# Top-k attention pipeline: third counting pass interleaved with score evacuation on ScalarE, and the VectorE head steps regrouped around the period boundary

A Trainium2 kernel in raw Bass, reviewed for correctness before it was run.

## The reference

~~~python
import numpy as np
import jax
import jax.numpy as jnp
def _softmax(x, axis=-1):
    return jax.nn.softmax(x, axis=axis)
def _gelu(x):
    return jax.nn.gelu(x, approximate=True)
def _silu(x):
    return jax.nn.silu(x)
def _sigmoid(x):
    return jax.nn.sigmoid(x)
def _layernorm(x, axis=-1, eps=1e-05):
    m = jnp.mean(x, axis=axis, keepdims=True)
    v = jnp.var(x, axis=axis, keepdims=True)
    return (x - m) / jnp.sqrt(v + eps)
def _scatter_add(tgt, idx, src, axis=0):
    return tgt.at[idx].add(src)
def _segment_sum(src, seg, n):
    return jax.ops.segment_sum(src, seg, n)
kernel_name = 'mk_prb_d1_jaxref_r8_91d995'
def setup_inputs(seed: int=0):
    np.random.seed(seed)
    _w = jnp.asarray
    def _L0_attn_setup():
        import jax, jax.numpy as jnp
        import numpy as np
        EMBED_DIM = 128
        HEADS = 16
        HEAD_DIM = EMBED_DIM // HEADS
        TOP_K_RATIO = 0.7
        NEG_FILL = -10000.0
        key = jax.random.key(seed)
        ks = jax.random.split(key, 5)
        B, T, E = (2, 256, EMBED_DIM)
        x = jax.random.normal(ks[0], (B, T, E), dtype=jnp.float32)
        s1 = 1.0 / np.sqrt(E)
        qkv_w = jax.random.uniform(ks[1], (3 * E, E), jnp.float32, -s1, s1)
        qkv_b = jax.random.uniform(ks[2], (3 * E,), jnp.float32, -s1, s1)
        out_w = jax.random.uniform(ks[3], (E, E), jnp.float32, -s1, s1)
        out_b = jax.random.uniform(ks[4], (E,), jnp.float32, -s1, s1)
        return {'x': x, 'qkv_w': qkv_w, 'qkv_b': qkv_b, 'out_w': out_w, 'out_b': out_b}
    _L0_attn_in = _L0_attn_setup()
    def _L0_ffn_setup():
        import jax, jax.numpy as jnp
        import numpy as np
        DIM = 128
        DEPTH = 6
        HEADS = 16
        DIM_HEAD = 64
        WINDOW = 32
        INNER = HEADS * DIM_HEAD
        DIM_INNER = int(DIM * 4 * 2 / 3)
        QK_SCALE = 8.0
        def shift_tokens(t):
            a, s = jnp.split(t, 2, -1)
            s = jnp.pad(s, ((0, 0), (1, 0), (0, 0)))[:, :-1]
            return jnp.concatenate([a, s], -1)
        def l2norm(t):
            return t / jnp.maximum(jnp.linalg.norm(t, axis=-1, keepdims=True), 1e-12)
        def rotate_half(x):
            x1, x2 = jnp.split(x, 2, -1)
            return jnp.concatenate([-x2, x1], -1)
        def rotary_tables(n):
            half = jnp.arange(0, DIM_HEAD, 2, dtype=jnp.float32)
            inv_freq = 1.0 / 10000.0 ** (half / DIM_HEAD)
            t = jnp.arange(n, dtype=jnp.float32)
            freqs = t[:, None] * inv_freq[None, :]
            freqs = jnp.concatenate([freqs, freqs], -1)
            base_scale = (half + 0.4 * DIM_HEAD) / (1.4 * DIM_HEAD)
            power = (t - n // 2) / (WINDOW // 2)
            scale = base_scale[None, :] ** power[:, None]
            scale = jnp.concatenate([scale, scale], -1)
            return (freqs, scale)
        def local_attention(q, k, v):
            b, h, n, d = q.shape
            w = WINDOW
            nw = n // w
            bq = q.reshape(b, h, nw, w, d)
            bk = k.reshape(b, h, nw, w, d)
            bv = v.reshape(b, h, nw, w, d)
            def look(t):
                p = jnp.pad(t, ((0, 0), (0, 0), (1, 0), (0, 0), (0, 0)))
                return jnp.concatenate([p[:, :, :nw], p[:, :, 1:]], axis=3)
            bk2, bv2 = (look(bk), look(bv))
            seq = jnp.arange(n).reshape(nw, w)
            seq_p = jnp.pad(seq, ((1, 0), (0, 0)), constant_values=-1)
            jt = jnp.concatenate([seq_p[:nw], seq_p[1:]], axis=1)
            it = seq[:, :, None]
            jb = jt[:, None, :]
            mask = (it < jb) | (it > jb + w) | (jb == -1)
            sim = jnp.einsum('bhwie,bhwje->bhwij', bq, bk2) * QK_SCALE
            sim = jnp.where(mask, -jnp.finfo(sim.dtype).max, sim)
            attn = jax.nn.softmax(sim, -1)
            out = jnp.einsum('bhwij,bhwje->bhwie', attn, bv2)
            return out.reshape(b, h, n, d)
        def attn_layer(x, Wqkv, qs, ksc, Wo):
            b, n, _ = x.shape
            qkv = x @ Wqkv
            q, k, v = jnp.split(qkv, 3, -1)
            sh = lambda t: t.reshape(b, n, HEADS, DIM_HEAD).transpose(0, 2, 1, 3)
            q, k, v = (sh(q), sh(k), sh(v))
            q = l2norm(q) * qs
            k = l2norm(k) * ksc
            freqs, scale = rotary_tables(n)
            cos, sin = (jnp.cos(freqs), jnp.sin(freqs))
            q = q * cos * scale + rotate_half(q) * sin * scale
            inv = 1.0 / scale
            k = k * cos * inv + rotate_half(k) * sin * inv
            out = local_attention(q, k, v)
            out = out.transpose(0, 2, 1, 3).reshape(b, n, INNER)
            return out @ Wo
        def ffn_layer(x, g, bln, W1, b1, W2, b2):
            mu = x.mean(-1, keepdims=True)
            var = ((x - mu) ** 2).mean(-1, keepdims=True)
            xn = (x - mu) / jnp.sqrt(var + 1e-05) * g + bln
            hg = xn @ W1 + b1
            a, gate = jnp.split(hg, 2, -1)
            return a * jax.nn.gelu(gate, approximate=False) @ W2 + b2
        key = jax.random.key(seed)
        ks = jax.random.split(key, 8)
        B, N = (2, 256)
        init = lambda k, shape: jax.random.normal(k, shape, jnp.float32) * 0.02
        return {'x': jax.random.normal(ks[0], (B, N, DIM), jnp.float32), 'Wqkv': init(ks[1], (DEPTH, DIM, 3 * INNER)), 'q_scale': jnp.ones((DEPTH, DIM_HEAD), jnp.float32), 'k_scale': jnp.ones((DEPTH, DIM_HEAD), jnp.float32), 'Wo': init(ks[2], (DEPTH, INNER, DIM)), 'ln_g': jnp.ones((DEPTH, DIM), jnp.float32), 'ln_b': jnp.zeros((DEPTH, DIM), jnp.float32), 'W1': init(ks[3], (DEPTH, DIM, 2 * DIM_INNER)), 'b1': jnp.zeros((DEPTH, 2 * DIM_INNER), jnp.float32), 'W2': init(ks[4], (DEPTH, DIM_INNER, DIM)), 'b2': jnp.zeros((DEPTH, DIM), jnp.float32)}
    _L0_ffn_in = _L0_ffn_setup()
    _d = {'L0_attn_x': _L0_attn_in['x'], 'L0_attn_qkv_w': _L0_attn_in['qkv_w'], 'L0_attn_qkv_b': _L0_attn_in['qkv_b'], 'L0_attn_out_w': _L0_attn_in['out_w'], 'L0_attn_out_b': _L0_attn_in['out_b'], 'L0_ffn_Wqkv': _L0_ffn_in['Wqkv'], 'L0_ffn_q_scale': _L0_ffn_in['q_scale'], 'L0_ffn_k_scale': _L0_ffn_in['k_scale'], 'L0_ffn_Wo': _L0_ffn_in['Wo'], 'L0_ffn_ln_g': _L0_ffn_in['ln_g'], 'L0_ffn_ln_b': _L0_ffn_in['ln_b'], 'L0_ffn_W1': _L0_ffn_in['W1'], 'L0_ffn_b1': _L0_ffn_in['b1'], 'L0_ffn_W2': _L0_ffn_in['W2'], 'L0_ffn_b2': _L0_ffn_in['b2']}
    _x0 = _d['L0_attn_x']
    _d['L0_attn_x'] = jax.random.normal(jax.random.fold_in(jax.random.key(seed), 1), (2, 1024, 128), dtype=_x0.dtype)
    del _x0
    return _d
def reference(L0_attn_x, L0_attn_qkv_w, L0_attn_qkv_b, L0_attn_out_w, L0_attn_out_b, L0_ffn_Wqkv, L0_ffn_q_scale, L0_ffn_k_scale, L0_ffn_Wo, L0_ffn_ln_g, L0_ffn_ln_b, L0_ffn_W1, L0_ffn_b1, L0_ffn_W2, L0_ffn_b2):
    def _L0_attn_ref(x, qkv_w, qkv_b, out_w, out_b):
        import jax, jax.numpy as jnp
        import numpy as np
        EMBED_DIM = 128
        HEADS = 16
        HEAD_DIM = EMBED_DIM // HEADS
        TOP_K_RATIO = 0.7
        NEG_FILL = -10000.0
        B, T, E = x.shape
        H, D = (HEADS, HEAD_DIM)
        k_top = max(1, int(TOP_K_RATIO * T))
        qkv = x @ qkv_w.T + qkv_b
        q, k, v = jnp.split(qkv, 3, axis=-1)
        split = lambda t: t.reshape(B, T, H, D).transpose(0, 2, 1, 3)
        q, k, v = (split(q), split(k), split(v))
        scores = jnp.einsum('bhqd,bhkd->bhqk', q, k) * D ** (-0.5)
        topk_vals, topk_idx = jax.lax.top_k(scores, k_top)
        sparse = jnp.full_like(scores, NEG_FILL)
        bi = jnp.arange(B)[:, None, None, None]
        hi = jnp.arange(H)[None, :, None, None]
        ti = jnp.arange(T)[None, None, :, None]
        sparse = sparse.at[bi, hi, ti, topk_idx].set(topk_vals)
        attn = jax.nn.softmax(sparse, axis=-1)
        ctx = jnp.einsum('bhqk,bhkd->bhqd', attn, v)
        ctx = ctx.transpose(0, 2, 1, 3).reshape(B, T, E)
        return ctx @ out_w.T + out_b
    def _L0_ffn_ref(x, Wqkv, q_scale, k_scale, Wo, ln_g, ln_b, W1, b1, W2, b2):
        import jax, jax.numpy as jnp
        import numpy as np
        DIM = 128
        DEPTH = 6
        HEADS = 16
        DIM_HEAD = 64
        WINDOW = 32
        INNER = HEADS * DIM_HEAD
        DIM_INNER = int(DIM * 4 * 2 / 3)
        QK_SCALE = 8.0
        def shift_tokens(t):
            a, s = jnp.split(t, 2, -1)
            s = jnp.pad(s, ((0, 0), (1, 0), (0, 0)))[:, :-1]
            return jnp.concatenate([a, s], -1)
        def l2norm(t):
            return t / jnp.maximum(jnp.linalg.norm(t, axis=-1, keepdims=True), 1e-12)
        def rotate_half(x):
            x1, x2 = jnp.split(x, 2, -1)
            return jnp.concatenate([-x2, x1], -1)
        def rotary_tables(n):
            half = jnp.arange(0, DIM_HEAD, 2, dtype=jnp.float32)
            inv_freq = 1.0 / 10000.0 ** (half / DIM_HEAD)
            t = jnp.arange(n, dtype=jnp.float32)
            freqs = t[:, None] * inv_freq[None, :]
            freqs = jnp.concatenate([freqs, freqs], -1)
            base_scale = (half + 0.4 * DIM_HEAD) / (1.4 * DIM_HEAD)
            power = (t - n // 2) / (WINDOW // 2)
            scale = base_scale[None, :] ** power[:, None]
            scale = jnp.concatenate([scale, scale], -1)
            return (freqs, scale)
        def local_attention(q, k, v):
            b, h, n, d = q.shape
            w = WINDOW
            nw = n // w
            bq = q.reshape(b, h, nw, w, d)
            bk = k.reshape(b, h, nw, w, d)
            bv = v.reshape(b, h, nw, w, d)
            def look(t):
                p = jnp.pad(t, ((0, 0), (0, 0), (1, 0), (0, 0), (0, 0)))
                return jnp.concatenate([p[:, :, :nw], p[:, :, 1:]], axis=3)
            bk2, bv2 = (look(bk), look(bv))
            seq = jnp.arange(n).reshape(nw, w)
            seq_p = jnp.pad(seq, ((1, 0), (0, 0)), constant_values=-1)
            jt = jnp.concatenate([seq_p[:nw], seq_p[1:]], axis=1)
            it = seq[:, :, None]
            jb = jt[:, None, :]
            mask = (it < jb) | (it > jb + w) | (jb == -1)
            sim = jnp.einsum('bhwie,bhwje->bhwij', bq, bk2) * QK_SCALE
            sim = jnp.where(mask, -jnp.finfo(sim.dtype).max, sim)
            attn = jax.nn.softmax(sim, -1)
            out = jnp.einsum('bhwij,bhwje->bhwie', attn, bv2)
            return out.reshape(b, h, n, d)
        def attn_layer(x, Wqkv, qs, ksc, Wo):
            b, n, _ = x.shape
            qkv = x @ Wqkv
            q, k, v = jnp.split(qkv, 3, -1)
            sh = lambda t: t.reshape(b, n, HEADS, DIM_HEAD).transpose(0, 2, 1, 3)
            q, k, v = (sh(q), sh(k), sh(v))
            q = l2norm(q) * qs
            k = l2norm(k) * ksc
            freqs, scale = rotary_tables(n)
            cos, sin = (jnp.cos(freqs), jnp.sin(freqs))
            q = q * cos * scale + rotate_half(q) * sin * scale
            inv = 1.0 / scale
            k = k * cos * inv + rotate_half(k) * sin * inv
            out = local_attention(q, k, v)
            out = out.transpose(0, 2, 1, 3).reshape(b, n, INNER)
            return out @ Wo
        def ffn_layer(x, g, bln, W1, b1, W2, b2):
            mu = x.mean(-1, keepdims=True)
            var = ((x - mu) ** 2).mean(-1, keepdims=True)
            xn = (x - mu) / jnp.sqrt(var + 1e-05) * g + bln
            hg = xn @ W1 + b1
            a, gate = jnp.split(hg, 2, -1)
            return a * jax.nn.gelu(gate, approximate=False) @ W2 + b2
        for i in range(DEPTH):
            x = attn_layer(shift_tokens(x), Wqkv[i], q_scale[i], k_scale[i], Wo[i]) + x
            x = ffn_layer(shift_tokens(x), ln_g[i], ln_b[i], W1[i], b1[i], W2[i], b2[i]) + x
        return x
    x = L0_attn_x
    xn = _layernorm(x, axis=-1)
    x = x + _L0_attn_ref(xn, L0_attn_qkv_w, L0_attn_qkv_b, L0_attn_out_w, L0_attn_out_b) + _L0_ffn_ref(xn, L0_ffn_Wqkv, L0_ffn_q_scale, L0_ffn_k_scale, L0_ffn_Wo, L0_ffn_ln_g, L0_ffn_ln_b, L0_ffn_W1, L0_ffn_b1, L0_ffn_W2, L0_ffn_b2)
    return x
_drawn_inputs = setup_inputs
def setup_inputs(seed=0):
    import zlib
    import numpy as np
    out = dict(_drawn_inputs(seed))
    spreads = {'L0_ffn_q_scale': (1.0, 0.6),
     'L0_ffn_k_scale': (1.0, 0.6),
     'L0_ffn_ln_g': (1.0, 0.6),
     'L0_ffn_ln_b': (0.0, 0.8),
     'L0_ffn_b1': (0.0, 0.8),
     'L0_ffn_b2': (0.0, 0.1)}
    factors = {'L0_attn_qkv_w': 3.864,
     'L0_attn_qkv_b': 3.338,
     'L0_ffn_W1': 3.643,
     'L0_ffn_W2': 3.576,
     'L0_attn_out_b': 6.671}
    for name, (base, spread) in spreads.items():
        noise = np.random.default_rng([zlib.crc32(name.encode()), seed]).standard_normal(out[name].shape)
        drawn = base * np.exp(spread * noise) if base else spread * noise
        out[name] = jnp.asarray(drawn.astype(out[name].dtype))
    for name, factor in factors.items():
        out[name] = (out[name] * factor).astype(out[name].dtype)
    return out
~~~

## The kernel before

This version passed the check below.

Parts that the change does not touch are left out, as marked.

~~~python
from contextlib import ExitStack
import concourse.bass as bass
from concourse import mybir
F32 = mybir.dt.float32
BF16 = mybir.dt.bfloat16
I32 = mybir.dt.int32
ALU = mybir.AluOpType
ACT = mybir.ActivationFunctionType
AX = mybir.AxisListType
ds = bass.ds
SKIP_A = False
FORCE = []
SKIP_B = False
P = 128
BANK = 512
EPS = 1e-5
B, T = 2, 1024
TOK = B * T
TILES = TOK // P
HEADS, HD = 16, 8
K_TOP = int(0.7 * T)
FILL = -10000.0
GROUPS = B * HEADS
QT = T // P
HALF = QT // 2
KBLK = T // P
UNITS = GROUPS * QT
SC = 2.0 ** -40
EXP_SCALE = HD ** -0.5 / SC
Z = -0.5221
DENSITY = 0.3481
WINDOW = 8
SQRT_BITS = float(0x1fbd1df5)
NEXT_UP = 2.0 ** -24 * 1.0001
class Steps:
    def __init__(self, eng, sem, base=0):
        self.eng, self.sem, self.base, self.n = eng, sem, base, 0
# ... lines 38 to 42 left out
def front(nc, ctx, A, M):
    sb = lambda n, s, d=F32: ctx.enter_context(nc.sbuf_tensor(n, s, d))
    sem = lambda n: ctx.enter_context(nc.semaphore(n))
    ps = M["ps"]
    with ExitStack() as own:
        osb = lambda n, s, d=F32: own.enter_context(nc.sbuf_tensor(n, s, d))
# ... lines 49 to 71 left out
        G = TOK // BANK
# ... lines 73 to 146 left out
def topk_attention(nc, ctx, M):
    ps = M["ps"]
    sem = lambda n: ctx.enter_context(nc.semaphore(n))
# ... lines 150 to 161 left out
    s_pt = sem("probs_t_ready")
    s_h = sem("dve_head_steps")
    s_t = sem("dve_tail_steps")
    s_c = sem("dve_context_steps")
    s_pe, s_pv, s_cx = (M[n] for n in ("pt_out", "pv_done", "ctx_out"))
    with ExitStack() as own:
        sb = lambda n, s, d=F32: own.enter_context(nc.sbuf_tensor(n, s, d))
        S = sb("scores", [P, 2, QT, T])
        E = sb("exps", [P, QT, T])
        U = sb("signed", [P, 4, T])
        Y = sb("pushed", [P, 2, T])
        PT = sb("probs_t", [P, 2, KBLK, P])
        junk_a = sb("junk_act", [P, QT, T], BF16)
        junk_d = U[:].bitcast(BF16).rearrange("p a (b t) -> p (a b) t", b=2)
        qm = sb("q_masked", [P, 2, T])
        st = lambda n: sb(n, [P, 2, QT])
        tot, cnt, mx, nb = (st(n) for n in ("row_sum", "count", "row_max", "exp_bias"))
        pt = sb("points", [P, 2, 4, 2, QT])
        step, diff, diff2 = (sb(n, [P, 2, QT]) for n in ("step", "diff", "diff_far"))
        sig, tmp = sb("sigma", [P, QT]), sb("tmp", [P, QT])
        cross = sb("crossed", [P, 2, QT], I32)
        side, sgn, x, nud, idx, idx2 = (st(n) for n in ("side", "sgn", "signed_thr", "nudged", "idx", "idx_next"))
        thr, num, kth, nxt, bad, tmp2 = (st(n) for n in ("thr", "exact_num", "kth", "next_value", "bad", "off"))
        bn = sb("bn", [P, 2, QT, 6])
        top8 = sb("top8", [P, QT, 8])
        hit = sb("hit", [P, QT, 8])
        pick = sb("pick", [P, QT, 8])
        rden = sb("rden", [P, QT])
        def within(n):
            return not isinstance(n, int) or 0 <= n < GROUPS
        def scores(pe, n, g):
            b = n // HEADS
            pe.wait_ge(s_qm, n + 1)
            for j in range(QT):
                if not (isinstance(n, int) and 8 * n + j < 2):
                    pe.wait_ge(s_ev, QT * n + j - 1)
                for h in range(2):
                    mm = nc.tensor.matmul(ps[:, BANK * (2 * (j % 2) + h):BANK * (2 * (j % 2) + h + 1)],
                                          qm[:, g, P * j:P * (j + 1)],
                                          M["k_t"][:, ds(b * T + BANK * h, BANK)], start=True, stop=True)
                mm.then_inc(s_sc, 1)
        def probs_t(pe, n, j):
            pe.wait_ge(s_p, QT * n + j + 1)
            for h in range(2):
                pe.wait_ge(s_pe, 2 * QT * n + 2 * j + h + 1)
                for c in range(4):
                    mm = nc.tensor.transpose(ps[:, BANK * (4 + h) + P * c:BANK * (4 + h) + P * (c + 1)],
                                             E[:, j, P * (4 * h + c):P * (4 * h + c + 1)], M["ident"][:])
                mm.then_inc(s_pt, 1)
        def pv(pe, n, g, j):
            if j == 0:
                pe.wait_ge(s_vh, n + 1)
            if j == 0:
                pe.wait_ge(s_cx, n + 2)
            pe.wait_ge(s_pe, 2 * QT * n + 2 * j + 4)
            o = BANK * (6 + j // HALF) + 16 * (j % HALF)
            for c in range(KBLK):
                mm = nc.tensor.matmul(ps[:, o:o + HD + 1], PT[:, j % 2, c, :], M["vh"][:, g, c, :],
                                      start=(c == 0), stop=(c == KBLK - 1))
            mm.then_inc(s_pv, 1)
        def pe_tail(pe, n, g):
            probs_t(pe, n, 0)
            for j in range(QT):
                if j + 1 < QT:
                    probs_t(pe, n, j + 1)
                pv(pe, n, g, j)
        def evacuate(act, n, g):
            for j in range(QT):
                if not (isinstance(n, int) and n < 2):
                    act.wait_ge(s_p, QT * n - 2 * QT + j + 1)
                act.wait_ge(s_sc, QT * n + j + 1)
                nc.scalar.activation(S[:, g, j, :], ps[:, 2 * BANK * (j % 2):2 * BANK * (j % 2 + 1)], ACT.Identity,
                                     accum_out=tot[:, g, j:j + 1]).then_inc(s_ev, 1)
        def count(act, n, g, k, tiles):
            if tiles[0] == 0:
                act.wait_ge(s_nt, 4 * n + k + 1)
                if not (isinstance(n, int) and n + k == 0):
                    act.wait_ge(s_ct, 3 * n + k)
            for j in tiles:
                ins = nc.scalar.activation(junk_a[:, j, :], S[:, g, j, :], ACT.Sign, bias=pt[:, g, k, 0, j:j + 1],
                                           accum_out=cnt[:, g, j:j + 1])
            if tiles[-1] == QT - 1:
                ins.then_inc(s_ct, 1)
        def exps(act, n, g, j):
            act.wait_ge(s_mx, n + 1)
            nc.scalar.activation(E[:, j, :], S[:, g, j, :], ACT.Exp, bias=nb[:, g, j:j + 1],
                                 scale=EXP_SCALE).then_inc(s_ex, 1)
        def evacuate_t(act, n, j):
            act.wait_ge(s_pv, QT * n + j + 1)
            for h in range(2):
                act.wait_ge(s_pt, 2 * QT * n + 2 * j + h + 1)
                nc.scalar.activation(PT[:, j % 2, 4 * h:4 * h + 4, :], ps[:, BANK * (4 + h):BANK * (5 + h)],
                                     ACT.Identity).then_inc(s_pe, 1)
        def signed(act, n, g, tiles):
            for j in tiles:
                act.wait_ge(s_sg, n + 1)
                if not (isinstance(n, int) and n == 0 and j < 4):
                    act.wait_ge(s_yp, QT * n + j - 3)
                nc.scalar.activation(U[:, j % 4, :], S[:, g, j, :], ACT.Identity, scale=sgn[:, g, j:j + 1]).then_inc(s_u, 1)
        SIGN = 3
        BESIDE = (((0, 3),), ((0, 3),), ((0, 2), (SIGN, 2)), ((SIGN, 2), (1, 1)), ((1, 3), (SIGN, 2)),
                  ((1, 3), (SIGN, 2), (1, 1)), ((2, 3),), ((2, 5),))
        def act_period(act, n, g):
            done = [0, 0, 0, 0]
            for j in range(QT):
                if within(n - 1):
                    evacuate_t(act, n - 1, j)
                if within(n):
                    exps(act, n, g, j)
                for k, m in BESIDE[j]:
                    tiles = range(done[k], done[k] + m)
                    if k == SIGN and within(n):
                        signed(act, n, g, tiles)
                    if k != SIGN and within(n + 1):
                        count(act, n + 1, 1 - g, k, tiles)
                    done[k] += m
            if within(n + 2):
                evacuate(act, n + 2, g)
        V = nc.vector
        def first_threshold(dve, own_, n, g):
            for j in range(QT):
                dve.wait_ge(s_ev, QT * n + j + 1)
                ins = V.bn_stats(bn[:, g, j, :], S[:, g, j, 0:P])
            own_.did(ins)
            own_.wait()
            own_.did(V.tensor_tensor(sig[:], bn[:, g, :, 2], bn[:, g, :, 5], ALU.add))
            own_.wait()
            own_.did(V.tensor_scalar(sig[:].bitcast(I32), sig[:].bitcast(I32), 0.5,
                                     SQRT_BITS - 3.5 * 2 ** 23, ALU.mult, ALU.add))
            own_.wait()
            own_.did(V.tensor_scalar(tmp[:], sig[:], -Z, None, ALU.mult))
            own_.did(V.tensor_scalar(step[:, 0, :], sig[:], 1.0 / (2 * T * DENSITY), None, ALU.mult))
            own_.did(V.memset(step[:, 1, :], 1.0))
            own_.wait()
            V.scalar_tensor_tensor(out=pt[:, g, 0, 0, :], in0=tot[:, g, :], scalar=-1.0 / T, in1=tmp[:],
                                   op0=ALU.mult, op1=ALU.add).then_inc(s_nt, 1)
        def next_threshold(dve, own_, n, g, k):
            new, old = pt[:, g, k], pt[:, g, max(k - 1, 0)]
            dve.wait_ge(s_ct, 3 * n + k + 1)
            own_.did(V.tensor_scalar(pt[:, g, k, 1, :], cnt[:, g, :], float(T - 2 * K_TOP), None, ALU.add))
            own_.wait()
            if k > 0:
                own_.did(V.tensor_tensor(diff[:], new, old, ALU.subtract))
                own_.did(V.tensor_tensor(tmp[:], new[:, 1, :], old[:, 1, :], ALU.mult))
                own_.wait()
                own_.did(V.tensor_scalar(cross[:, k - 1, :], tmp[:], 0.0, None, ALU.is_lt))
                crossed = lambda c: cross[:, c, :].unsqueeze(1).to_broadcast([P, 2, QT])
                if k == 2:
                    own_.did(V.tensor_tensor(diff2[:], diff[:], step[:], ALU.add))
                    own_.wait()
                    dve.sem_inc(M["passed"], 1)
                    own_.did(V.copy_predicated(step[:], crossed(0), diff2[:]))
                own_.wait()
                dve.sem_inc(M["passed"], 1)
                own_.did(V.copy_predicated(step[:], crossed(k - 1), diff[:]))
                own_.wait()
            own_.did(V.reciprocal(tmp[:], step[:, 1, :]))
            own_.wait()
            own_.did(V.tensor_tensor(tmp[:], tmp[:], step[:, 0, :], ALU.mult))
            own_.wait()
            own_.did(V.tensor_tensor(tmp[:], tmp[:], pt[:, g, k, 1, :], ALU.mult))
            own_.wait()
            V.tensor_tensor(pt[:, g, k + 1, 0, :], pt[:, g, k, 0, :], tmp[:], ALU.subtract).then_inc(s_nt, 1)
        def row_max(dve, own_, n, g):
            for j in range(QT):
                ins = V.tensor_reduce(mx[:, g, j:j + 1], S[:, g, j, :], AX.X, ALU.max)
            own_.did(ins)
            own_.wait()
            V.tensor_scalar(nb[:, g, :], mx[:, g, :], -EXP_SCALE, None, ALU.mult).then_inc(s_mx, 1)
        def exact_count(dve, own_, n, g):
            c = slice(0, QT)
            own_.did(V.tensor_scalar(thr[:, g, c], pt[:, g, 3, 0, c], -1.0, None, ALU.mult))
            own_.wait()
            for j in range(QT):
                ins = V.tensor_scalar(junk_d[:, j, :], S[:, g, j, :], thr[:, g, j:j + 1], None, ALU.is_ge, ALU.add,
                                      accum_out=num[:, g, j:j + 1])
            own_.did(ins)
            own_.wait()
            own_.did(V.tensor_scalar(side[:, g, c], num[:, g, c], K_TOP - 0.5, None, ALU.is_ge))
            own_.wait()
# ... lines 342 to 369 left out
                both(pushed, 0)
            dve.wait_ge(s_yp, QT * n + 2 * batch + 2)
            dve.sem_inc(M["passed"], 1)
            both(largest, batch)
            own_.wait()
            if batch < QT // 2 - 1:
                both(pushed, batch + 1)
        def hits(g, at):
            return V.tensor_tensor(hit[:], M["iota8"][:].unsqueeze(1).to_broadcast([P, QT, 8]),
                                   at[:, g, :].unsqueeze(2).to_broadcast([P, QT, 8]), ALU.is_equal)
        def select(dve, own_, n, g):
            own_.did(hits(g, idx))
            own_.wait()
            own_.did(V.tensor_tensor(pick[:], hit[:], top8[:], ALU.mult))
            own_.wait()
            own_.did(V.tensor_reduce(kth[:, g, :], pick[:], AX.X, ALU.add))
            own_.wait()
            own_.did(V.tensor_tensor(thr[:, g, :], kth[:, g, :], sgn[:, g, :], ALU.mult))
            own_.wait()
        def flag_step(own_, n, g, step):
            bad_if = lambda value, bound, op: V.scalar_tensor_tensor(
                out=bad[:, g, :], in0=value[:, g, :], scalar=bound, in1=bad[:, g, :], op0=op, op1=ALU.add)
            if step == 0:
                own_.did(hits(g, idx2))
                own_.did(V.tensor_scalar(bad[:, g, :], tot[:, g, :], -(2.0 ** -2), None, ALU.is_lt))
            elif step == 1:
                own_.did(V.tensor_tensor(pick[:], hit[:], top8[:], ALU.mult))
                own_.did(V.tensor_tensor(tmp2[:, g, :], idx[:, g, :], side[:, g, :], ALU.subtract))
            elif step == 2:
                own_.did(V.tensor_reduce(nxt[:, g, :], pick[:], AX.X, ALU.add))
                own_.did(bad_if(tmp2, WINDOW - 1.5, ALU.is_gt))
            elif step == 3:
                own_.did(V.tensor_tensor(nxt[:, g, :], kth[:, g, :], nxt[:, g, :], ALU.is_equal))
                own_.did(bad_if(mx, 2.0 ** -13, ALU.is_gt))
            elif step == 4:
                own_.did(bad_if(nxt, 0.5, ALU.is_gt))
            elif step == 5:
                own_.did(bad_if(mx, 0.9 * FILL / EXP_SCALE, ALU.is_lt))
            elif step == 6:
                own_.did(V.scalar_tensor_tensor(out=M["flags"][:, ds(QT * n, QT)], in0=x[:, g, :],
                                                scalar=0.0, in1=bad[:, g, :], op0=ALU.is_equal, op1=ALU.add))
        def probs(dve, own_, n, g):
            for j in range(QT):
                flag_step(own_, n, g, j)
                dve.wait_ge(s_ex, QT * n + j + 1)
                V.scalar_tensor_tensor(out=E[:, j, :], in0=S[:, g, j, :], scalar=thr[:, g, j:j + 1], in1=E[:, j, :],
                                       op0=ALU.is_ge, op1=ALU.mult).then_inc(s_p, 1)
                own_.wait()
        def context(dve, own_, n):
            b, h = n // HEADS, n % HEADS
            dve.wait_ge(s_pv, 2 + QT * n + QT)
            out = ps[:, BANK * 6:BANK * 8].rearrange("p (x c) -> p x c", x=2)[:, :, 0:16 * HALF]
            out = out.rearrange("p x (j e) -> p x j e", e=16)
            den = rden[:].rearrange("p (x j) -> p x j", x=2)
            own_.did(V.tensor_scalar(den, out[:, :, :, HD], 1e-30, None, ALU.max))
            own_.wait()
            own_.did(V.reciprocal(rden[:], rden[:]))
            own_.wait()
            for xy in range(2):
                ins = V.tensor_tensor(M["ctx"][:, ds(b * QT + HALF * xy, HALF), ds(h * HD, HD)], out[:, xy, :, 0:HD],
                                      den[:, xy, :].unsqueeze(2).to_broadcast([P, HALF, HD]), ALU.mult)
            ins.then_inc(s_cx, 1)
        HEAD_STEPS = 6 + 4 + 8 + 10 + 1
        TAIL_STEPS = 10 + QT + 4 + 11
        def dve_period(dve, n, g):
            head = Steps(dve, s_h, HEAD_STEPS * (n + 1)) if within(n + 1) else None
            tail = Steps(dve, s_t, TAIL_STEPS * n) if within(n) else None
            late = Steps(dve, s_c, 2 * (n - 1)) if within(n - 1) else None
            H = lambda f, *a: f(dve, head, n + 1, 1 - g, *a) if head else None
            L = lambda f, *a: f(dve, tail, n, g, *a) if tail else None
            H(first_threshold)
            L(exact_count)
            L(near_values, 0)
            H(next_threshold, 0)
            L(near_values, 1)
            L(near_values, 2)
            L(near_values, 3)
            H(next_threshold, 1)
            L(select)
            L(probs)
            if late:
                context(dve, late, n - 1)
            H(next_threshold, 2)
            H(row_max)
            assert head is None or head.n == HEAD_STEPS, head.n
            assert tail is None or tail.n == TAIL_STEPS, tail.n
        with nc.Block() as block:
            @block.gpsimd
            def _(pool):
                def q_masked(n, g):
                    if not isinstance(n, int) or n > 1:
                        pool.wait_ge(s_sc, QT * n - QT)
                    nc.gpsimd.tensor_tensor(qm[:, g, :], M["q_t"][:, ds((n // HEADS) * T, T)],
                                            M["hmask"][:, ds(n % HEADS, 1)].to_broadcast([P, T]),
                                            ALU.mult).then_inc(s_qm, 1)
                def v_head(n, g):
                    if not isinstance(n, int) or n > 1:
                        pool.wait_ge(s_pv, QT * n - QT + 2)
                    nc.gpsimd.tensor_copy(M["vh"][:, g, :, 0:HD],
                                          M["v"][:, ds((n // HEADS) * QT, QT), ds((n % HEADS) * HD, HD)]).then_inc(s_vh, 1)
                q_masked(0, 0)
                q_masked(1, 1)
                v_head(0, 0)
                q_masked(2, 0)
                v_head(1, 1)
                with pool.Fori(1, GROUPS // 2 - 1) as i:
                    q_masked(2 * i + 1, 1)
                    v_head(2 * i, 0)
                    q_masked(2 * i + 2, 0)
                    v_head(2 * i + 1, 1)
                q_masked(GROUPS - 1, 1)
                v_head(GROUPS - 2, 0)
                v_head(GROUPS - 1, 1)
            def periods(Fori, period):
                for n in range(-2, 2):
                    period(n, n % 2)
                with Fori(0, GROUPS // 2 - 2) as i:
                    period(2 * i + 2, 0)
                    period(2 * i + 3, 1)
                for n in range(GROUPS - 2, GROUPS + 1):
                    period(n, n % 2)
            @block.tensor
            def _(pe):
                def period(n, g):
                    if within(n - 1):
                        pe_tail(pe, n - 1, 1 - g)
                    if within(n + 2):
                        scores(pe, n + 2, g)
                periods(pe.Fori, period)
            @block.scalar
            def _(act):
                periods(act.Fori, lambda n, g: act_period(act, n, g))
            @block.vector
            def _(dve):
                periods(dve.Fori, lambda n, g: dve_period(dve, n, g))
def repair(nc, M):
    ps = M["ps"]
    V = nc.vector
    DROP = T - K_TOP
    ROUNDS, AT = DROP // 8, DROP % 8
    FILL_SC = FILL / EXP_SCALE
    with ExitStack() as own:
        sb = lambda n, s, d=F32: own.enter_context(nc.sbuf_tensor(n, s, d))
        sem = lambda n: own.enter_context(nc.semaphore(n))
        marks, marked = sb("unit_marks", [1, UNITS], I32), sb("any_mark", [1, 1], I32)
        marks_f, marked_f = sb("unit_marks_f", [1, UNITS]), sb("any_mark_f", [1, 1])
        before, before_f = sb("marks_before", [1, UNITS], I32), sb("marks_before_f", [1, UNITS])
        qr, vr = sb("q_unit", [P, P]), sb("v_unit", [P, KBLK, HD + 1])
        S, W, X, E = (sb(n, [P, T]) for n in ("r_scores", "r_left", "r_sparse", "r_exps"))
# ... lines 519 to 533 left out
        DVE_STEPS = 2 + 2 * ROUNDS + 12
# ... lines 535 to 548 left out
        with nc.Block() as block:
# ... lines 550 to 596 left out
            def _(dve):
# ... lines 598 to 606 left out
                def work(u, k):
                    n, j = u // QT, u % QT
                    b, h = n // HEADS, n % HEADS
                    st = Steps(dve, s_d, DVE_STEPS * k)
                    def ready():
                        st.wait()
# ... lines 613 to 654 left out
                    V.tensor_scalar(M["ctx"][:, ds(b * QT + j, 1), ds(h * HD, HD)].rearrange("p a e -> p (a e)"),
                                    out[:, 0:HD], rden[:], None, ALU.mult).then_inc(s_done, 1)
                    assert st.n == DVE_STEPS, st.n
                units(dve, work)
DEPTH = 6
BH, BD = 16, 64
INNER = BH * BD
WIN = 32
PAIRS = BH // 2
DI = int(P * 4 * 2 / 3)
CH = [(0, P), (P, P), (2 * P, DI - 2 * P)]
QK_SCALE = 8.0
MASKED = -1e30
G = TOK // BANK
RSQRT_BITS = float(0x5f3759df)
QK = 2 * INNER
def local_transformer(nc, ctx, A, M):
    ps = M["ps"]
    sem = lambda n: ctx.enter_context(nc.semaphore(n))
    xa, xb = M["xa"], M["xb"]
    V = nc.vector
    with ExitStack() as own:
        sb = lambda n, s, d=F32: own.enter_context(nc.sbuf_tensor(n, s, d))
# ... lines 678 to 747 left out
        s_ge = sem("b_gelu")
        s_h = sem("b_hidden")
        s_o = sem("b_mlp_out")
        s_fo = sem("b_layer_done")
        tile_at = lambda t: (t // QT, (t % QT) * P)
        ring = lambda i: ps[:, BANK * (4 + i % 2):BANK * (5 + i % 2)]
        CREDIT = 12
        V_, CT_, PT_, TQ_, TK_ = "v", "ctx turned", "probs turned", "q turned", "k turned"
        USES = [(V_, 0), (V_, 1), (TQ_, 0), (TK_, 0)]
# ... lines 757 to 759 left out
        PLACE = {use: 2 * i for i, use in enumerate(USES)}
        FILLS = {use: 2 * i for i, use in enumerate(u for u in USES if u[0] != V_)}
        def steady(table, step, what, t):
            return table[what, t] if isinstance(t, int) else table[what, 5] + step * (t - 5)
        def emptied(l, what, t, i):
            return 160 * l + steady(PLACE, 10, what, t) + i + 1 + CREDIT
# ... lines 766 to 781 left out
        EARLY = range(G - 1)
        LATE = G - 1
        norm_bank = lambda g: cols(ps, g if g < LATE else 4)
        def within(t):
            return not isinstance(t, int) or 0 <= t < TILES
        with nc.Block() as block:
            @block.sync
            def _(sp):
                sp.dma_start(rot[:], A["b_rot"]).then_inc(s_fix, 16)
                sp.dma_start(mask[:], A["b_mask"]).then_inc(s_fix, 16)
                for s, k in ((s_v, 4), (s_qn, 2), (s_c, CREDIT), (s_yo, 1), (s_co, 1), (s_fo, G), (s_s, 2),
                             (s_f, 2), (s_pv, 2), (s_h, 3), (s_ge, 3), (s_o, 2), (s_e, 1),
                             (s_v2[0], 256), (s_v2[1], 256)):
                    sp.sem_inc(s, k)
# ... lines 796 to 800 left out
                def weights_mlp(l):
                    for t, a in ((w1, "b_w1"), (w2, "b_w2"), (b1, "b_b1"), (vecs, "b_vecs")):
                        src = A[a][ds(l, 1)]
                        src = src.rearrange("l p c n -> (l p) c n") if a == "b_w2" else src.rearrange("l p n -> (l p) n")
                        sp.dma_start(t[:], src).then_inc(s_wf, 16)
                def v_windows(l, t1, p):
# ... lines 807 to 810 left out
                    for par in range(2):
                        for w in range(4):
                            lo = 64 * par
                            src = vt[WIN * w:WIN * (w + 1), p, par, :]
                            old = vt[WIN * (w - 1):WIN * w, p, par, :] if w else vt[3 * WIN:, 1 - p, par, :]
                            sp.dma_start(v2[lo + WIN:lo + 2 * WIN, p, w, :], src).then_inc(s_v2[p], 16)
                            sp.dma_start(v2[lo:lo + WIN, p, w, :], old).then_inc(s_v2[p], 16)
# ... lines 818 to 824 left out
                def period(l, t, p):
                    if within(t + 2):
                        v_windows(l, t + 2, p)
                def section(l):
# ... lines 829 to 848 left out
            def _(pool):
# ... lines 850 to 867 left out
                def period(l, t, p):
                    if within(t + 2):
                        cosines(l, t + 2)
                def section(l):
# ... lines 872 to 888 left out
            def _(pe):
# ... lines 890 to 934 left out
                def probs_v(l, t, p, *between):
# ... lines 936 to 939 left out
                    pe.sem_inc(M["passed"], 1)
                    cuts = (0, BH // 2, 3 * BH // 4, BH) if between else (0, BH)
                    for i in range(len(cuts) - 1):
                        mm = windows(lambda half, c, w: pt[half, c, WIN * w:WIN * (w + 1)],
# ... lines 944 to 968 left out
                def period(l, t, p):
                    scores(l, t, p)
                    def ctx_half(i):
                        if within(t - 1):
                            if i == 0:
                                pe.wait_ge(s_yo, TILES * l + t)
                            turn_ctx(l, t - 1, (i,))
                    if within(t + 2):
                        project(l, t + 2, p, ctx_half)
                    else:
                        ctx_half(0)
                        ctx_half(1)
# ... lines 981 to 988 left out
                    turn(l, t, PT_, lambda c: pe_[:, 2 * c:2 * c + 2, :])
                    if within(t + 1):
                        turn_q(l, t + 1)
                        probs_v(l, t, p, lambda: turn_k(l, t + 1, (0,)), lambda: turn_k(l, t + 1, (1,)))
                    else:
                        probs_v(l, t, p)
                    if within(t - 1):
                        project_out(l, t - 1, (TK_, t + 1) if within(t + 1) else (PT_, t))
                def epilogue(l):
                    pe.wait_ge(s_yo, TILES * (l + 1))
# ... lines 999 to 1015 left out
                def up(l, g):
                    pe.wait_ge(s_xn, G * l + g + 1)
                    for c, (o, m) in enumerate(CH):
                        pe.wait_ge(s_ge, 3 * (G * l + g) + c + 1)
                        nc.tensor.matmul(ps[0:m, BANK * (1 + c):BANK * (2 + c)], w1[:, DI + o:DI + o + m], cols(xs, g),
                                         start=True, stop=True).then_inc(s_g, 1)
                        pe.wait_ge(s_h, 3 * (G * l + g) + c + 1)
                        nc.tensor.matmul(ps[0:m, BANK * (5 + c):BANK * (6 + c)], w1[:, o:o + m], cols(xs, g),
                                         start=True, stop=True).then_inc(s_a, 1)
                def down(l, g):
                    pe.wait_ge(s_fo, G + G * l + g)
                    for c, (o, m) in enumerate(CH):
                        pe.wait_ge(s_h, 3 + 3 * (G * l + g) + c + 1)
                        mm = nc.tensor.matmul(ps[:, 0:BANK], w2[0:m, c, :], hid[0:m, g % 2, c, :],
                                              start=(c == 0), stop=(c == 2))
# ... lines 1031 to 1033 left out
            def _(act):
# ... lines 1035 to 1041 left out
                def halo(l, t, p):
                    n = TILES * l + t
                    act.wait_ge(s_s, n + 1)
                    if isinstance(t, int) and t == 0:
                        act.wait_ge(s_c, 160 * l + CREDIT)
                    else:
                        act.wait_ge(s_c, emptied(l, TK_, t - 1, 1))
                    nc.scalar.copy(k_t[:, p, :, 0:WIN], k_t[:, 1 - p, :, P:P + WIN]).then_inc(s_halo, 1)
# ... lines 1050 to 1082 left out
                def period(l, t, p):
                    if within(t + 1):
                        halo(l, t + 1, 1 - p)
                    if within(t + 2):
                        stage(l, t + 2, p)
                    if isinstance(t, int) and t == TILES - 2:
                        for g in EARLY:
                            shifted(l, g)
                    if within(t - 1):
                        turned_out(l, t - 1, CT_, lambda c: ct[:, c, :], (0,))
                    if within(t + 2):
                        squares(l, t + 2, 0)
                    exps(l, t)
                    if within(t - 1):
                        turned_out(l, t - 1, CT_, lambda c: ct[:, c, :], (1,))
                    if within(t + 2):
                        v_out(l, t + 2, p, (0,))
                        squares(l, t + 2, 1)
                        v_out(l, t + 2, p, (1,))
                    turned_out(l, t, PT_, lambda c: pt[:, c, :])
                    if within(t + 1):
                        qk_out(l, t + 1, 1 - p)
                    if not within(t + 2):
                        for g in EARLY:
                            (squared if t == TILES - 2 else deviation)(l, g)
                def epilogue(l):
                    turned_out(l, TILES - 1, CT_, lambda c: ct[:, c, :])
# ... lines 1110 to 1132 left out
                def gelus(l, g):
                    for c, (o, m) in enumerate(CH):
                        act.wait_ge(s_g, 3 * (G * l + g) + c + 1)
                        act.wait_ge(s_h, 3 * (G * l + g) + c + 1)
                        nc.scalar.activation(gel[0:m, c, :], ps[0:m, BANK * (1 + c):BANK * (2 + c)], ACT.Gelu,
                                             bias=b1[0:m, 3 + c:4 + c]).then_inc(s_ge, 1)
# ... lines 1139 to 1141 left out
            def _(dve):
                N_STEPS, S_STEPS = 13 + 4, 3
                def normed(l, t1):
                    n = TILES * l + t1
                    st = Steps(dve, s_1, N_STEPS * n)
                    dve.wait_ge(s_sq, 2 * n + 2)
                    st.did(V.tensor_reduce(ss[:], sq[:], AX.X, ALU.add))
# ... lines 1149 to 1154 left out
                    for _ in range(3):
# ... lines 1156 to 1160 left out
                        st.wait()
                    dve.wait_ge(s_cos, 2 * n) if not (isinstance(t1, int) and t1 == 0) else None
                    for i in range(2):
                        V.tensor_tensor(qk[:, BH * i:BH * (i + 1), :],
# ... lines 1165 to 1167 left out
                def rotated(l, t1):
                    n = TILES * l + t1
                    st = Steps(dve, s_1, N_STEPS * n)
                    st.n = 13
                    if not (isinstance(t1, int) and t1 == 0):
# ... lines 1173 to 1182 left out
                    for i in range(2):
                        dve.wait_ge(s_cos, 2 * n + i + 1)
                        V.tensor_tensor(rs[:, BH * i:BH * (i + 1), :], rs[:, BH * i:BH * (i + 1), :],
                                        rc[:, BH * i:BH * (i + 1), :], ALU.add).then_inc(s_r, 1)
                    assert st.n == N_STEPS, st.n
                def softmax(l, t):
                    n = TILES * l + t
                    st = Steps(dve, s_2, S_STEPS * n)
                    dve.wait_ge(s_s, 2 + n + 1)
                    dve.wait_ge(s_e, n + 1)
# ... lines 1193 to 1199 left out
                def row_sums(l, t):
                    n = TILES * l + t
                    st = Steps(dve, s_2, S_STEPS * n)
                    st.n = 1
                    dve.wait_ge(s_e, n + 2)
# ... lines 1205 to 1227 left out
                def period(l, t, p):
                    softmax(l, t)
                    row_sums(l, t)
                    if within(t + 2):
                        normed(l, t + 2)
                    elif t == TILES - 2:
                        for g in EARLY:
                            centred(l, g)
                    else:
                        rstd(l, 0)
                    context(l, t)
                    if within(t - 1):
                        added(l, t - 1)
                    if within(t + 2):
                        rotated(l, t + 2)
                def epilogue(l):
# ... lines 1244 to 1266 left out
                def hidden(l, g):
                    dve.wait_ge(s_o, G * l + g + 1)
                    for c, (o, m) in enumerate(CH):
                        dve.wait_ge(s_ge, 3 + 3 * (G * l + g) + c + 1)
                        dve.wait_ge(s_a, 3 * (G * l + g) + c + 1)
                        V.scalar_tensor_tensor(out=hid[0:m, g % 2, c, :], in0=ps[0:m, BANK * (5 + c):BANK * (6 + c)],
                                               scalar=b1[0:m, c:c + 1], in1=gel[0:m, c, :],
                                               op0=ALU.add, op1=ALU.mult).then_inc(s_h, 1)
                def mlp_added(l, g):
                    b, at = g * BANK // T, g * BANK % T
# ... lines 1277 to 1281 left out
def join(nc, A, M, out):
    ps = M["ps"]
    V = nc.vector
    with ExitStack() as own:
        sb = lambda n, s: own.enter_context(nc.sbuf_tensor(n, s, F32))
        sem = lambda n: own.enter_context(nc.semaphore(n))
# ... lines 1288 to 1327 left out
def build(nc, A, out):
    with ExitStack() as ctx:
        sb = lambda n, s, d=F32: ctx.enter_context(nc.sbuf_tensor(n, s, d))
        M = {
            "ps": ctx.enter_context(nc.psum_tensor("ps", [P, 8 * BANK], F32)),
# ... lines 1333 to 1335 left out
        M["passed"] = ctx.enter_context(nc.semaphore("waits_passed"))
        with ExitStack() as own:
            sa = lambda n, s, d=F32: own.enter_context(nc.sbuf_tensor(n, s, d))
# ... lines 1339 to 1343 left out
            for name in ("pt_out", "pv_done", "ctx_out"):
                M[name] = own.enter_context(nc.semaphore(name))
            front(nc, own, A, M)
            if not SKIP_A:
                topk_attention(nc, own, M)
                if FORCE:
                    with nc.semaphore("zz") as zz, nc.Block() as block:
# ... lines 1351 to 1356 left out
            else:
                with nc.semaphore("zz") as zz, nc.Block() as block:
# ... lines 1359 to 1416 left out
def kernel(**inputs):
# ... lines 1418 to 1422 left out
    A = {k: nc.dram_tensor(k, a.shape, F32, kind="ExternalInput").ap() for k, a in arrays.items()}
    out = nc.dram_tensor("out_t", (P, TOK), F32, kind="ExternalOutput").ap()
# ... lines 1425 to 1428 left out
~~~

## The change

The change aims to shorten each period of the top-k attention pipeline. On ScalarE the third counting pass of group n+1 is taken out of `BESIDE` and alternated, tile by tile, with the evacuation of group n+2's scores, so the engine has work while each score matmul completes. On VectorE `row_max` moves ahead of the last threshold update so that it runs beside that pass. `first_threshold` for group n+2 moves from the start of the next period to the end of this one, so its threshold is ready when the next period opens.

~~~diff
--- before.py
+++ after.py
@@ -224,10 +224,10 @@
             for j in range(QT):
                 if j + 1 < QT:
                     probs_t(pe, n, j + 1)
                 pv(pe, n, g, j)
-        def evacuate(act, n, g):
-            for j in range(QT):
+        def evacuate(act, n, g, tiles):
+            for j in tiles:
                 if not (isinstance(n, int) and n < 2):
                     act.wait_ge(s_p, QT * n - 2 * QT + j + 1)
                 act.wait_ge(s_sc, QT * n + j + 1)
                 nc.scalar.activation(S[:, g, j, :], ps[:, 2 * BANK * (j % 2):2 * BANK * (j % 2 + 1)], ACT.Identity,
@@ -259,9 +259,9 @@
                     act.wait_ge(s_yp, QT * n + j - 3)
                 nc.scalar.activation(U[:, j % 4, :], S[:, g, j, :], ACT.Identity, scale=sgn[:, g, j:j + 1]).then_inc(s_u, 1)
         SIGN = 3
         BESIDE = (((0, 3),), ((0, 3),), ((0, 2), (SIGN, 2)), ((SIGN, 2), (1, 1)), ((1, 3), (SIGN, 2)),
-                  ((1, 3), (SIGN, 2), (1, 1)), ((2, 3),), ((2, 5),))
+                  ((1, 2), (SIGN, 2)), ((1, 2),), ())
         def act_period(act, n, g):
             done = [0, 0, 0, 0]
             for j in range(QT):
                 if within(n - 1):
@@ -274,10 +274,13 @@
                         signed(act, n, g, tiles)
                     if k != SIGN and within(n + 1):
                         count(act, n + 1, 1 - g, k, tiles)
                     done[k] += m
-            if within(n + 2):
-                evacuate(act, n + 2, g)
+            for j in range(QT):
+                if within(n + 2):
+                    evacuate(act, n + 2, g, (j,))
+                if within(n + 1):
+                    count(act, n + 1, 1 - g, 2, (j,))
         V = nc.vector
         def first_threshold(dve, own_, n, g):
             for j in range(QT):
                 dve.wait_ge(s_ev, QT * n + j + 1)
@@ -428,17 +431,20 @@
             for xy in range(2):
                 ins = V.tensor_tensor(M["ctx"][:, ds(b * QT + HALF * xy, HALF), ds(h * HD, HD)], out[:, xy, :, 0:HD],
                                       den[:, xy, :].unsqueeze(2).to_broadcast([P, HALF, HD]), ALU.mult)
             ins.then_inc(s_cx, 1)
-        HEAD_STEPS = 6 + 4 + 8 + 10 + 1
+        FIRST_STEPS = 6
+        HEAD_STEPS = FIRST_STEPS + 4 + 8 + 10 + 1
         TAIL_STEPS = 10 + QT + 4 + 11
         def dve_period(dve, n, g):
             head = Steps(dve, s_h, HEAD_STEPS * (n + 1)) if within(n + 1) else None
+            following = Steps(dve, s_h, HEAD_STEPS * (n + 2)) if within(n + 2) else None
             tail = Steps(dve, s_t, TAIL_STEPS * n) if within(n) else None
             late = Steps(dve, s_c, 2 * (n - 1)) if within(n - 1) else None
             H = lambda f, *a: f(dve, head, n + 1, 1 - g, *a) if head else None
             L = lambda f, *a: f(dve, tail, n, g, *a) if tail else None
-            H(first_threshold)
+            if head:
+                head.n = FIRST_STEPS
             L(exact_count)
             L(near_values, 0)
             H(next_threshold, 0)
             L(near_values, 1)
@@ -448,10 +454,13 @@
             L(select)
             L(probs)
             if late:
                 context(dve, late, n - 1)
+            H(row_max)
             H(next_threshold, 2)
-            H(row_max)
+            if following:
+                first_threshold(dve, following, n + 2, g)
+                assert following.n == FIRST_STEPS
             assert head is None or head.n == HEAD_STEPS, head.n
             assert tail is None or tail.n == TAIL_STEPS, tail.n
         with nc.Block() as block:
             @block.gpsimd
~~~

## The check

The check is the build for the chip, then a run in the instruction-level simulator with its race detector on. The run must end, and the outputs must be finite and agree with the reference within bounds. The ways it can end:

A. it passes
B. a data race: two accesses to the same memory (SBUF, PSUM or DRAM) that nothing orders, a PSUM bank conflict among them
C. a semaphore race: a wait that different increments can meet, or an increment or clear that is not ordered with a wait and can change what the wait sees
D. deadlock or hang: instructions wait on each other for ever, whether the build finds the cycle, the simulator stops, or the run times out
E. NaN or inf turns up in an output or on the way
F. wrong values: finite, but they differ from the reference by more than the check allows
G. a read of memory that was never written or still holds another tile's data, or an access out of bounds
H. the build refuses the kernel: no space, an operand or instruction that the hardware rules do not allow, or a check of the builder such as low-precision accumulation
I. the chip stops the program with an error

## The review, before the run

**ScalarE schedule.** The new `BESIDE` gives 3+3+2 = 8 tiles for pass 0, 1+3+2+2 = 8 for pass 1 and 2+2+2+2 = 8 for `SIGN`. Pass 2 gets its 8 from the closing loop. `count(..., 2, (j,))` waits only at j = 0 and increments `s_ct` only at j = 7, so there are still three increments per group.

**Deadlock.** `evacuate(n+2, j)` waits for `s_p` from `probs(n, j)`. On VectorE that follows `next_threshold` 1, which needs only pass 1, finished in `BESIDE[6]`. Pass 2 waits for `s_nt >= 4(n+1)+3`, also produced before `probs`. VectorE's `next_threshold` 2 then waits for `s_ct = 3(n+1)+3`. ScalarE reaches that after `evacuate(n+2, 7)`, which needs only `probs(n, 7)` and PE scores. No cycle. The signed tiles still wait on `s_yp` values that `near_values(0)` supplies.

**PSUM score banks.** `scores` still waits on `s_ev` at `QT*n + j - 1`. The `j % 2` double buffering is unchanged.

**S and tot.** Tile j of slot g is overwritten only after `s_p` for group n, tile j. `tot[:, g]` was read in `flag_step` 0, earlier on VectorE. Safe.

**cnt and junk_a.** Pass 2 waits for `s_nt` from `next_threshold` 1, which has read `cnt`, and for `s_ct` of the previous pass. Safe.

**Semaphore counts.** `first_threshold` makes 6 `did` calls, matching `FIRST_STEPS`; the head total is still 6+4+8+10+1 = 29. `following` starts at 29(n+2), exactly where `head` ends. `s_nt` increments keep their order within and across groups. Period -2 runs `first_threshold(0)` from base 0, and period -1 starts its head at 6. Safe.

**sig, tmp, step.** The last operation of `next_threshold` 2 reads `tmp`. `first_threshold(n+2)` completes and waits on `bn_stats` before writing `tmp`, so this is safe where it runs.

**pt slot 3: least trust.** `next_threshold(n+1, 2)` ends with `V.tensor_tensor(pt[:, g, k + 1, 0, :], ...).then_inc(s_nt, 1)` and no `own_.wait()`. The reader is the first operation of `exact_count` in the next period: `V.tensor_scalar(thr[:, g, c], pt[:, g, 3, 0, c], ...)`. No wait stands at the head of `exact_count`. ScalarE waits for `s_nt` up to 4n+3 within a group, so nothing hands 4n+4 back to VectorE.

Before the change, `row_max` came after that write. Its `own_.did(ins)` and `own_.wait()` on a later instruction of the same in-order engine covered the write. Now `row_max` comes first, and the cover is the set of waits inside `first_threshold(n+2)`, which runs only under `if following:`.

With GROUPS = 32, in the unrolled period n = 30:
- `within(31)` is true, so `next_threshold(31, 2)` writes `pt[:, 1, 3, 0, :]`.
- `within(32)` is false, so `following` is None and `first_threshold` does not run.
- Period 31 has `head` None and starts with `exact_count(31)`, reading `pt[:, 1, 3, 0, :]`.

The write and the read are adjacent VectorE instructions with no semaphore wait between them. The Trainium skill's VectorE page says the pipeline drain does not make a same-engine read-after-write safe and that AWS's compiler treats one as needing a semaphore. The kernel follows this elsewhere with waits such as `own_.wait()`. Groups 0 to 30 are covered; group 31 is not. The race detector should report the pair on `points`.

An `own_.wait()` cannot name this write, because it increments `s_nt`. A VectorE wait for `s_nt >= 4n+4` at the head of `exact_count`, or `row_max` back in last place among the head steps, would close it.

**Numerics.** The arithmetic is unchanged; only order moves. `row_max` uses `mx` and `nb`, which `next_threshold` does not touch.

Chances: A 6%, B 87%, C 2%, D 2%, E 0.5%, F 1%, G 0.5%, H 0.5%, I 0.5%.

Forecast: B

## The result

The version failed with a data race.

~~~text
RaceCondition: Single-core race (core 0)
READ(points) without proper synchronization with prior op WRITE(points) which is DVE instruction #3445, but this READ is only synchronized with DVE instructions through #3444.
Prior Instruction I-4104 : DVE TensorTensor wait:S[dve_head_steps]>=928 out=[dt.float32@points_set+112:[[128, 128], [1, 8]]] in=[dt.float32@points_set+96:[[128, 128], [1, 8]], dt.float32@tmp_set:[[8, 128], [1, 8]]] op=AluOpType.subtract  update:S[threshold_ready]++1
Current Instruction I-4105 : DVE TensorScalarPtr out=[dt.float32@thr_set+8:[[16, 128], [1, 8]]] in=[dt.float32@points_set+112:[[128, 128], [1, 8]], -1] op0=AluOpType.mult reverse0=False op1=AluOpType.bypass reverse1=False apply_transpose=False is_tensor_scalar_addr=False is_scalar_tensor_tensor=False is_tensor_tensor_scan=False negate_second_output=False  update:S[dve_tail_steps]++1
~~~

## The repair

A later version passed the same check. Against the failing version:

~~~diff
--- before.py
+++ after.py
@@ -327,18 +327,19 @@
             V.tensor_tensor(pt[:, g, k + 1, 0, :], pt[:, g, k, 0, :], tmp[:], ALU.subtract).then_inc(s_nt, 1)
         def row_max(dve, own_, n, g):
             for j in range(QT):
                 ins = V.tensor_reduce(mx[:, g, j:j + 1], S[:, g, j, :], AX.X, ALU.max)
             own_.did(ins)
             own_.wait()
             V.tensor_scalar(nb[:, g, :], mx[:, g, :], -EXP_SCALE, None, ALU.mult).then_inc(s_mx, 1)
         def exact_count(dve, own_, n, g):
             c = slice(0, QT)
+            dve.wait_ge(s_nt, 4 * n + 4)
             own_.did(V.tensor_scalar(thr[:, g, c], pt[:, g, 3, 0, c], -1.0, None, ALU.mult))
             own_.wait()
             for j in range(QT):
                 ins = V.tensor_scalar(junk_d[:, j, :], S[:, g, j, :], thr[:, g, j:j + 1], None, ALU.is_ge, ALU.add,
                                       accum_out=num[:, g, j:j + 1])
             own_.did(ins)
             own_.wait()
             own_.did(V.tensor_scalar(side[:, g, c], num[:, g, c], K_TOP - 0.5, None, ALU.is_ge))
             own_.wait()
~~~

## Why

**Fault.** `next_threshold` at k = 2 ends with `V.tensor_tensor(pt[:, g, k + 1, 0, :], ...).then_inc(s_nt, 1)`. The write is not counted in `Steps`, and no wait follows it. The first VectorE instruction to read it is the opening operation of `exact_count` in the next period, which reads `pt[:, g, 3, 0, c]`. No wait stood in front of that read either.

**Before the change.** `H(row_max)` ran after `H(next_threshold, 2)`. Its `own_.did(ins)` and `own_.wait()` waited for a later VectorE instruction, and that covered the threshold write in every period that had a head. Nothing in `exact_count` or `next_threshold` stated this dependence.

**After the change.** `row_max` runs first, so its wait comes before the write. What now stands between write and read is the set of waits inside `first_threshold`, and that call is guarded by `if following:`. In period n, `following` exists only when `within(n + 2)` holds.

**The uncovered trip.** With GROUPS = 32 the last unrolled periods are 30, 31 and 32.
- In period 30, `within(31)` holds, so the head for group 31 runs and writes its last threshold.
- In the same period `within(32)` fails, so no `first_threshold` follows.
- Period 31 has no head and opens with `exact_count` for group 31.

So the write and the read are consecutive VectorE instructions. For groups 0 to 30 the condition holds in the period that writes the threshold, and the waits of `first_threshold` cover it.

**The message agrees in its numbers.**
- The prior instruction waits for `dve_head_steps` >= 928. HEAD_STEPS is 6+4+8+10+1 = 29, and 29 × 32 = 928, which is the full count of group 31's head.
- `points` has shape [P, 2, 4, 2, QT], so slot g takes 64 elements and step k takes 16. Offset 112 is 64 + 48, which is g = 1, k = 3; offset 96 is g = 1, k = 2.
- `thr_set+8` is slot g = 1.
- The tool names the write as DVE #3445 and says the read is synchronised only through #3444. The wait for 928 covers the last multiply into `tmp`, not the subtraction itself.

**Repair.** The one added line is `dve.wait_ge(s_nt, 4 * n + 4)` at the head of `exact_count`. Each group raises `s_nt` four times: once in `first_threshold` and three times in `next_threshold`. All these increments come from VectorE in program order, so the (4n+4)th is the threshold write for group n. For n = 31 the target is 128, the final value.

For earlier groups `first_threshold` for n+1 has already been issued too, so the count goes on to 4n+5 and the wait is still met. The line orders the read on the completion of the write itself. It cures the fault for every group, whatever is scheduled between the two. It does not merely quiet the checker.

The repair leaves the new `BESIDE`, the tile-by-tile `evacuate` and `count` loop, and the place of `row_max` as they were, and the later version passed. Those parts therefore did not have to be undone, though moving `row_max` is what took away the old cover.

**Not settled.** The tool reports one pair, and the values the unordered read would have returned are not shown.

## On a chip

It could do harm on a chip: the Trainium skill's VectorE page says that the drain between two VectorE instructions does not make a same-engine read-after-write safe, and reports stale reads measured on trn2. Here the read is the very next instruction and covers only eight fp32 columns, so group 31 could be counted against an old threshold. This exact pair was not run on a chip, and whether the later flagging and `repair` would correct the result is not shown.

## The review in hindsight

The review was right in letter, place and trip. The deciding step was to ask what had covered the last threshold write before the move, and to find that it was `row_max`'s wait on a later instruction. It then tested the replacement cover, `if following:`, at the end of the range, where `within(32)` is false while `within(31)` still holds.

It predicted the pair on `points` in slot 1, step 3, which is offset 112 in the message, and the adjacency of the two instructions. The first of its two proposed closures, a wait for `s_nt >= 4n+4` at the head of `exact_count`, is the line the repair added. No run of the other, putting `row_max` back in last place, is shown for this arrangement. No real flaw shows in the steps that the result tests.

## What to carry to other kernels

When instructions on one engine are reordered, list the writes that have no wait of their own and find which later wait covered each of them; moving that later instruction ahead of the write removes that cover. Where the new cover sits under a condition such as `within(n + 2)`, work out the first and last trips with real numbers, because a software pipeline drops its stages there. A wait at the reader on the semaphore that the write itself raises does not depend on what is scheduled in between, but check that no other increment can bring that semaphore to the awaited value before the write completes.
